# A change to a kernel

A Trainium2 kernel in raw Bass. Each change is traced through the code before it is run; then its result is given, and at the end why.

## The inputs

From the reference program:

~~~python
kernel_name = 'mk_conv_seq_d2_conv_nhwc512_r2_5fb94e'
~~~

The reference program's inputs, by name, type and shape:

~~~text
x: float32 [4, 32, 32, 256]
L0_conv_ln_g: float32 [256]
L0_conv_ln_b: float32 [256]
L0_conv_wq: float32 [256, 256]
L0_conv_bq: float32 [256]
L0_conv_wv: float32 [256, 256]
L0_conv_bv: float32 [256]
L0_conv_dw_w: float32 [256, 1, 7, 7]
L0_conv_dw_b: float32 [256]
L0_conv_pw_w: float32 [2, 256, 1, 1]
L0_conv_mq_w: float32 [256, 256]
L0_conv_mq_b: float32 [256]
L0_conv_mk_w: float32 [256, 256]
L0_conv_mk_b: float32 [256]
L0_conv_mv_w: float32 [256, 256]
L0_conv_mv_b: float32 [256]
L0_conv_mo_w: float32 [256, 256]
L0_conv_mo_b: float32 [256]
L0_conv_mlp_w: float32 [256, 256]
L0_conv_mlp_b: float32 [256]
L1_conv_w_theta: float32 [256, 32]
L1_conv_b_theta: float32 [32]
L1_conv_w_phi: float32 [256, 32]
L1_conv_b_phi: float32 [32]
L1_conv_w_g: float32 [256, 128]
L1_conv_b_g: float32 [128]
L1_conv_w_o: float32 [128, 256]
L1_conv_b_o: float32 [256]
L1_conv_sigma: float32 []
~~~

## The kernel

This version passes the check below. Parts that the changes do not touch are left out, as marked.

~~~python
from contextlib import ExitStack
import numpy as np
import concourse.bass as bass
from concourse import mybir
F32 = mybir.dt.float32
F32R = mybir.dt.float32r
I32 = mybir.dt.int32
ALU = mybir.AluOpType
ACT = mybir.ActivationFunctionType
AX = mybir.AxisListType
P = 128
B, H, W, C = 4, 32, 32, 256
HW = H * W
NT = HW // P
CB = C // P
R, KS = 2, 7
HG_, WG_ = H // R, W // R
S_ = HG_ * WG_
# ... lines 19 to 22 left out
NJ = HW // C
# ... lines 24 to 28 left out
UNITS = NHG * NJ
STEPS = UNITS + 3
NEWTON = 3
RSQRT_STEPS = 3 + 3 * NEWTON
# ... lines 33 to 40 left out
K_M32 = K_YP + NT
K_N = K_M32 + 32
def shape_constants():
    k = np.zeros((P, K_N), np.float32)
    p = np.arange(P)
    k[:, K_ID:K_ID + P] = np.eye(P)
    ref_x = (np.arange(WG_, dtype=np.float32) + np.float32(0.5)) * np.float32(2.0 / WG_) - np.float32(1.0)
    ref_y = (np.arange(HG_, dtype=np.float32) + np.float32(0.5)) * np.float32(2.0 / HG_) - np.float32(1.0)
    k[:, K_REF:K_REF + S_] = np.repeat(ref_x, HG_)[None]
    k[:, K_REF + S_:K_REF + 2 * S_] = np.tile(ref_y, WG_)[None]
    k[:, K_XP] = -(p % W)
    for t in range(NT):
        k[:, K_YP + t] = -((P // W) * t + p // W)
# ... lines 54 to 67 stand in the diff
        self.uses = {key: n for n, key in enumerate(uses)}
        assert len(self.uses) == len(uses)
    def full(self, b, key):
        return b * len(self.uses) + (self.uses[key] + 2)
    def empty(self, b, key):
        return b * len(self.uses) + (self.uses[key] + 1)
    def done(self, b, key):
        return b * len(self.uses) + (self.uses[key] + 2)
class Use:
    def __init__(self, tile, filled, drained, before):
        self.tile, self.filled, self.drained = tile, filled, drained
        self.empty = before + 1
        self.full = before + 2
        self.done = before + 2
class Ring:
    def __init__(self, tiles, filled, drained, first, body, last, held=None):
        self.filled, self.drained = filled, drained
        self.tiles = tiles
        self.bank, holds, k = {}, {}, 0
        for key, _ in body:
            holds = {bank: until for bank, until in holds.items() if until != key}
            while k in holds:
                k = (k + 1) % len(tiles)
            self.bank[key] = k
            if key in (held or {}):
                holds[k] = held[key]
            k = (k + 1) % len(tiles)
        self.segments = {"first": first, "body": body, "last": last}
        self.delta = dict(body)
    def count(self, segment, k, until=None):
        order = self.segments[segment]
        return sum(self.bank[key] == k for key, _ in (order if until is None else order[:order.index(until)]))
    def turns_before(self, turn, k):
        if isinstance(turn, int) and turn == 0:
            return 0
        return (turn - 1) * self.count("body", k) + self.count("first", k)
    def make(self, k, before):
        return Use(self.tiles[k], self.filled[k], self.drained[k], before)
    def use(self, key, image):
        k = self.bank[key]
        turn, delta = image - self.delta[key], self.delta[key]
        if isinstance(image, int):
# ... lines 110 to 113 left out
            segment = "first" if turn == 0 else "last" if turn == B - 1 else "body"
# ... lines 115 to 117 left out
    def previous(self, key, image):
        k = self.bank[key]
        if isinstance(image, int):
            return self.make(k, -1) if image == 0 else self.use(key, image - 1)
        entry = (key, self.delta[key])
        after = min(self.count(segment, k) - self.count(segment, k, entry) for segment in ("first", "body")
                    if entry in self.segments[segment])
        return self.make(k, self.turns_before(image - self.delta[key], k) - after)
def build(nc, a, out):
    x_rows = a["x"].rearrange("b h w c -> b (h w) c")
    out_rows = out.rearrange("b h w c -> b (h w) c")
    ctx = ExitStack()
    with ctx:
        def sb(name, shape, dt=F32):
            return ctx.enter_context(nc.sbuf_tensor(name, shape, dt))
        def sem(name):
            return ctx.enter_context(nc.semaphore(name))
# ... lines 135 to 137 left out
        wq = sb("wq", [P, CB, C])
        w_qh = sb("w_qh", [P, CB, C])
        w_kh = sb("w_kh", [P, CB, C])
        w_vh = sb("w_vh", [P, CB, C])
        mo = sb("mo", [P, CB, C])
        mlp = sb("mlp", [P, CB, C])
        w_tp = sb("w_tp", [P, CB, 2 * C8])
        w_g = sb("w_g", [P, CB, C2])
# ... lines 146 to 161 left out
        pw_all = sb("pw_all", [P, CB, 2, P])
        conv_w = sb("conv_w", [P, 8, 2, KS, 32])
        ones = sb("ones", [P, 32])
        xa = sb("xa", [P, NT, C])
        xln = sb("xln", [P, NT, C])
        hat = xln
        qpad = sb("qpad", [P, CB, 2, PLANE, PADW])
        cstack = sb("cstack", [P, 4, CROWS, PADW])
        gel = sb("gel", [P, CB, S_])
        pos = sb("pos", [P, 2, S_])
        hat_x = sb("hat_x", [P, S_])
        samp = sb("samp", [P, CB, C])
# ... lines 174 to 179 left out
        st1 = sb("st1", [P, NT, 6])
        mv1 = sb("mv1", [P, NT, 2])
        rs1 = sb("rs1", [P, 4, NT])
        k_st = sb("k_st", [P, HQ, NHG, S_], F32R)
        q_st = sb("q_st", [P, NH, HW], F32R)
        vh = sb("vh", [P, 2, C])
# ... lines 186 to 193 left out
        xb = sb("xb", [P, 2, NJ, C])
        z = sb("z", [P, 2, NJ, C])
        zn = sb("zn", [P, 2, NJ, C])
        mid = zn
        st2 = sb("st2", [P, NT, 6])
        mv2 = sb("mv2", [P, NT, 2])
        rs2 = sb("rs2", [P, 4, NT])
        zt = sb("zt", [P, CB, HW])
# ... lines 202 to 206 left out
        rd1 = sb("rd1", [P, NT])
# ... lines 208 to 218 left out
        mvb_all = zt[:, 1, 0:C]
        vec_rows = zt[0:N_ROWS, 1, C:C + 3 * P].rearrange("p (n c) -> p n c", n=3)
        dw_g = zt[:, 1, 640:640 + 16 * KS].rearrange("p (k h x) -> p k h x", k=8, h=2)
        ps_s = ctx.enter_context(nc.psum_tensor("ps_s", [P, 4, S_], F32))
        ps_t = ctx.enter_context(nc.psum_tensor("ps_t", [P, 4, S_], F32))
        ps_v = ctx.enter_context(nc.psum_tensor("ps_v", [P, 2, S_], F32))
        ps_d = [ctx.enter_context(nc.psum_tensor(f"ps_d{k}", [P, 2, S_], F32)) for k in range(3)]
        two = range(2)
# ... lines 227 to 233 stand in the diff
                    5: [("g", lh) for lh in two], 6: [("gt",)], 7: [("mxt1", lh) for lh in two],
                    10: [("ag", lh) for lh in two] + [("den",)] + [("o", cb, jp) for cb in two for jp in two]}
        def keyed(keys, delta):
            return [(key, delta) for key in keys]
        def in_turn(l1, front):
            order = keyed(l1_order[-1] if l1 else [], -1)
            for s in range(STEPS):
                order += keyed([("mxt", s - 1)] if 1 <= s <= UNITS else [], 0)
                if l1 and s == 3:
                    order += keyed(l1_order[s], -1)
                if front:
                    for cb in range(CB):
                        order += keyed(qimg[cb] if s == QIMG_AT[cb] else [], 1)
                        order += keyed([conv[cb]] if s == CONV_AT[cb] else [], 1)
                    order += keyed([("qh", *QUERY_AT[s])] if s in QUERY_AT else [], 1)
                    order += keyed(qh[1] + [("off",)] if s == STEPS - 1 else [], 1)
                if l1 and s != 3:
                    order += keyed(l1_order.get(s, []), -1)
            order += keyed([("z", cb, jp) for cb in two for jp in two], 0)
            order += keyed([("samp",)] if front else [], 1)
            order += keyed([("znt", 0, k) for k in range(CB)], 0)
            order += keyed([("kh",), ("vh",)] if front else [], 1)
# ... lines 256 to 258 left out
        s_units = {s: [("s", s, cb) for cb in two] for s in range(UNITS)}
        t_units = {s: [("t", s - 2, pr) for pr in two] for s in range(2, UNITS + 2)}
        s_l1 = {5 + lh: [("s1", lh)] for lh in two}
        t_l1 = {8 + lh: [("t1", lh)] for lh in two}
        l1_last = keyed([key for s in sorted(l1_order) for key in l1_order[s]], 0)
        ring = Ring(ps_d, [sem(f"dense{k}_filled") for k in range(3)], [sem(f"dense{k}_drained") for k in range(3)],
                    keyed(front_order, 0) + in_turn(False, True), in_turn(True, True), in_turn(True, False) + l1_last,
                    held={("conv", 0): ("qh", 0, 0), ("conv", 1): ("qh", 1, 0)})
        use = ring.use
        s_ring, t_ring = [
            Ring([ps], [sem(f"{name}_filled")], [sem(f"{name}_drained")], score_order(units, {}),
                 score_order(units, l1), score_order(units, l1) + keyed([key for n in sorted(l1) for key in l1[n]], 0))
# ... lines 271 to 278 stand in the diff
        setup_dve = sem("setup_copies")
# ... lines 280 to 291 stand in the diff
        conv_in = [signal(f"conv_in{cb}", 4, 16) for cb in range(CB)]
        conv_done = signal("conv_gelu", CB)
        pos_step = signal("pos_step", 3)
        hat_dist = signal("hat_dist", 1 + NT)
        hat_relu = signal("hat_relu", 2)
        hat_done = signal("hat_done", 1)
        k_hi_done = signal("k_hi_done", 1)
        k_in = signal("k_in", 3, 16, credit=True)
        q_hi_done = signal("q_hi_done", NHG * 2)
        q_in = [signal(f"q_in{hg}", 3, 16, credit=True) for hg in range(NHG)]
        max_hi = signal("max_hi", UNITS)
        max_split = signal("max_split", UNITS, credit=True)
        max_in = [signal(f"max_in{k}", UNITS // 2, 16, credit=True) for k in range(2)]
# ... lines 305 to 308 left out
        ln2_stat = signal("ln2_stat", NT, credit=True)
        ln2_aggr = signal("ln2_aggr", NT)
        rsqrt2 = signal("rsqrt2", RSQRT_STEPS, credit=True)
        zn_done = signal("zn_done", NT)
        gelu_done = signal("mlp_gelu", 4)
        y_done = signal("y_done", 2, credit=True)
# ... lines 315 to 320 left out
        max1_split = signal("max1_split", 2, credit=True)
        max1_in = [signal(f"max1_in{k}", 1, 16, credit=True) for k in range(2)]
        rd1_step = signal("rd1_step", 2)
        out_stored = signal("out_stored", 1, 16, credit=True)
        class Loads:
            def __init__(self, name):
                self.sem, self.pairs = sem(name), []
# ... lines 328 to 333 left out
            def start(self, sp):
                for dst, src in self.pairs:
                    sp.dma_start(dst, src).then_inc(self.sem, 16)
            def wait(self, eng):
                eng.wait_ge(self.sem, 16 * len(self.pairs))
        for_q, for_norm, for_conv, for_fused, for_rest = [
            Loads(f"loaded_for_{name}") for name in ("q", "norm", "conv", "fused", "rest")]
        for_q.add(consts[:], a["shape_constants"])
        for_q.add_matrix(wq[:], a["L0_conv_wq"])
# ... lines 343 to 346 left out
        for at, name in ((0, "bq"), (2, "bv"), (4, "mq_b"), (6, "mk_b"), (8, "ln_g"), (10, "ln_b"), (12, "dw_b")):
            for_conv.add(vec_rows[at:at + 2, 0, :], a["L0_conv_" + name].rearrange("(t p) -> t p", p=P))
        for_conv.add(vec_rows[14:18, 0, :], a["L0_conv_pw_w"].rearrange("o (t p) h w -> (o t) (h w p)", p=P))
        for at, name in ((18, "b_theta"), (19, "b_phi")):
            for_conv.add(vec_rows[at:at + 1, 0, 0:C8], a["L1_conv_" + name].rearrange("(a p) -> a p", a=1))
        for_conv.add(vec_rows[20:21, 0, :], a["L1_conv_b_g"].rearrange("(a p) -> a p", a=1))
        dw = a["L0_conv_dw_w"].rearrange("(b c k) o h w -> c b k (o h) w", b=CB, k=4)
        for dy in range(KS):
            hi, g = divmod(dy, 4)
            for cb in range(CB):
# ... lines 357 to 362 left out
        for_rest.add_matrix(mo[:], a["L0_conv_mo_w"])
        for_rest.add_to_all_rows(mob_all[:], a["L0_conv_mo_b"])
        for_rest.add_matrix(mlp[:], a["L0_conv_mlp_w"])
        for_rest.add_to_all_rows(mlpb_all[:], a["L0_conv_mlp_b"])
        for_rest.add_matrix(w_tp[:, :, 0:C8], a["L1_conv_w_theta"])
        for_rest.add_matrix(w_tp[:, :, C8:2 * C8], a["L1_conv_w_phi"])
        for_rest.add_matrix(w_g[:], a["L1_conv_w_g"])
        for_rest.add(w_o[:], a["L1_conv_w_o"])
        for_rest.add_to_all_rows(bo_all[:], a["L1_conv_b_o"])
        for_rest.add(sigma[:], a["L1_conv_sigma"].rearrange("(a c) -> a c", a=1).broadcast_to([P, 1]))
        gates = {n: sem(f"gate_{n}") for n in ("sp", "dve", "pool")}
        def gate(eng, name):
            eng.sem_inc(gates[name], 1)
        def conv_tile(b, cb):
            if isinstance(b, int) and b == 0 and cb:
# ... lines 378 to 384 left out
        def _(sp):
# ... lines 386 to 393 left out
            def load_a(b):
                sp.wait_ge(xln_ready.sem, xln_ready.before(b, 2))
                gate(sp, "sp")
                k = ring.previous(("samp",), b)
                sp.wait_ge(k.drained, k.done)
                gate(sp, "sp")
                sp.dma_start(xa[:], x_rows[b].rearrange("(t p) c -> p t c", p=P)).then_inc(xa_in.sem, 16)
            def load_b(b):
# ... lines 402 to 407 left out
                sp.dma_start(xb[:], x_rows[b].rearrange("(k p j) c -> p k j c", k=2, j=NJ)).then_inc(xb_in.sem, 16)
            def stack_conv(b, cb):
                for jp in range(2):
                    k = use(("qimg", cb, jp), b)
                    sp.wait_ge(k.drained, k.done)
                    gate(sp, "sp")
                if isinstance(b, int) and b == 0:
                    pass
                elif cb:
                    k = use(("conv", 0), b)
# ... lines 418 to 427 left out
            def stack_q(b, hg):
                for jp in range(2):
                    k = use(("qh", hg, jp), b)
                    sp.wait_ge(k.drained, k.done)
                    gate(sp, "sp")
                if not (isinstance(b, int) and b == 0):
                    k = t_ring.use(("t", hg * NJ + NJ - 1, 1), b - 1)
# ... lines 435 to 440 left out
            def stack_k(b):
                k = use(("kh",), b)
# ... lines 443 to 447 left out
            def max_row(b, u):
                hg, j = divmod(u, NJ)
# ... lines 450 to 461 left out
            def store(b):
# ... lines 463 to 467 left out
                sp.dma_start(out_rows[b].rearrange("(k p j) c -> p k j c", k=2, j=NJ), z[:]).then_inc(out_stored.sem, 16)
            def turn(pb, b, nb):
                if nb is not None:
                    load_a(nb)
                stack_k(b)
                load_b(b)
                for s in range(STEPS):
                    if 1 <= s <= UNITS:
                        max_row(b, s - 1)
                    if nb is not None and s == CONV_AT[0] - 1:
                        stack_conv(nb, 0)
                    if nb is not None and s == CONV_AT[1] - 1:
                        stack_conv(nb, 1)
                    if pb is not None and s == 7:
                        max_rows1(pb)
                    if nb is not None and s == 8:
                        stack_q(nb, 0)
                if nb is not None:
# ... lines 486 to 500 stand in the diff
            with sp.Fori(1, B - 1) as b:
                turn(b - 1, b, b + 1)
            turn(B - 2, B - 1, None)
            max_rows1(B - 1)
            store(B - 1)
            sp.wait_ge(out_stored.sem, out_stored.at(B - 1, 1))
        @block.tensor
        def _(pe):
            def turn_weights(w, ps):
                for nt in range(2):
                    for kt in range(2):
                        ins = pe.transpose(ps[:, nt, kt * P:(kt + 1) * P], w[:, kt, nt * P:(nt + 1) * P], ident)
                ins.then_inc(setup_pe, 1)
            def multiply_weights(wt, m, ps):
                for kt in range(2):
                    for nt in range(2):
                        ins = pe.matmul(ps[:, kt, :], wt[:, nt, kt * P:(kt + 1) * P], m[:, nt, :],
# ... lines 518 to 525 stand in the diff
                                       ident[0:N_ROWS, 0:N_ROWS])
                ins.then_inc(setup_pe, 1)
            def setup_queries():
                for_fused.wait(pe)
                turn_weights(t_wv, ps_s[:, 2:4, :])
                pe.wait_ge(setup_dve, D_MKP)
                multiply_weights(t_wqt, t_mqp, ps_t[:, 0:2, :])
                for n, (m, bc) in enumerate(((t_mqp, bq_c), (t_mkp, bv_c))):
# ... lines 534 to 538 left out
            def setup_values():
                pe.wait_ge(setup_dve, D_WVT)
                multiply_weights(t_wvt, t_mkp, ps_t[:, 2:4, :])
                multiply_weights(t_wvt, t_mv, ps_s[:, 0:2, :])
                pe.wait_ge(setup_pool, 6)
                for nt in range(2):
                    ins = pe.matmul(ps_s[:, 2, :], t_bv[:, nt, :], t_mv[:, nt, :], start=nt == 0, stop=nt == 1)
                ins.then_inc(setup_pe, 1)
            def open_bank(key, b):
                k = use(key, b)
                pe.wait_ge(k.drained, k.empty)
                return k.tile
            def close_bank(key, b, ins):
                ins.then_inc(use(key, b).filled, 1)
            def read_by(key, b):
                k = use(key, b)
# ... lines 555 to 562 stand in the diff
                        ins = pe.matmul(ps[:, jj, :], xln[:, t, cb * P:(cb + 1) * P], wq[:, kt, :],
                                        start=kt == 0, stop=kt == 1)
                close_bank(("qimg", cb, jp), b, ins)
            def conv_part(b, cb, hi, shifts):
                if hi == 0 and 0 in shifts:
                    open_bank(("conv", cb), b)
                    pe.wait_ge(conv_in[cb].sem, conv_in[cb].at(b, 4))
                ps = use(("conv", cb), b).tile
# ... lines 571 to 576 left out
                if hi == 1 and KS - 1 in shifts:
                    close_bank(("conv", cb), b, ins)
            def offsets(b):
                ps = open_bank(("off",), b)
                pe.wait_ge(conv_done.sem, conv_done.at(b, CB))
                for o in range(2):
                    for kt in range(CB):
                        ins = pe.matmul(ps[:, o, :], pw_all[:, kt, o, :], gel[:, kt, :], start=kt == 0, stop=kt == 1)
                close_bank(("off",), b, ins)
            def queries(b, hg, jp):
                ps = open_bank(("qh", hg, jp), b)
# ... lines 588 to 591 left out
                close_bank(("qh", hg, jp), b, ins)
            def sample(b):
                ps = open_bank(("samp",), b)
                pe.wait_ge(hat_done.sem, hat_done.at(b, 1))
                for st in range(2):
                    for t in range(NT):
                        ins = pe.matmul(ps[:, st, :], hat[:, t, st * P:(st + 1) * P], xa[:, t, :],
                                        start=t == 0, stop=t == NT - 1)
                close_bank(("samp",), b, ins)
            def keys(b):
                ps = open_bank(("kh",), b)
                read_by(("samp",), b)
                for hg in range(NHG):
                    for st in range(2):
                        ins = pe.matmul(ps[:, hg, :], w_kh[:, st, hg * P:(hg + 1) * P], samp[:, st, :],
                                        start=st == 0, stop=st == 1)
                close_bank(("kh",), b, ins)
            def value_rows(b):
                ps = open_bank(("vh",), b)
                for rb in range(2):
                    for st in range(2):
                        ins = pe.matmul(ps[:, rb, :], samp[:, st, rb * P:(rb + 1) * P], w_vh[:, st, :],
                                        start=st == 0, stop=st == 1)
                close_bank(("vh",), b, ins)
            def scores(b, u, cb):
                hg, j = divmod(u, NJ)
# ... lines 618 to 623 left out
                for h in range(HQ):
                    ins = pe.matmul(ps_s[:, h, :], q_st[0:96, hg * HQ + h, j * S_ + cb * P:j * S_ + (cb + 1) * P],
# ... lines 626 to 634 left out
            def shifted(b, u, pr):
                hg, j = divmod(u, NJ)
# ... lines 637 to 646 left out
            def values(b, u):
                hg = u // NJ
# ... lines 649 to 651 left out
                if u == 0:
                    read_by(("vh",), b)
                for den in range(2):
                    for mt in range(2):
                        for h in range(HQ):
                            hh = hg * HQ + h
                            wt = ones[:] if den else vh[:, mt, hh * HD:(hh + 1) * HD]
# ... lines 659 to 671 left out
            def turn_rows(b, cb):
                for kt in range(CB):
                    ps = open_bank(("znt", cb, kt), b)
                    if kt == 0:
                        pe.wait_ge(zn_done.sem, zn_done.at(b, (cb + 1) * NJ))
                    for j in range(NJ):
# ... lines 678 to 680 left out
            def mlp_rows(b, cb):
                for jp in range(2):
# ... lines 683 to 686 left out
                    for jj in range(2):
                        j = 2 * jp + jj
                        for kt in range(CB):
# ... lines 690 to 692 left out
            def turn_output(b, cb):
                for kt in range(CB):
# ... lines 695 to 697 left out
                    for j in range(NJ):
# ... lines 699 to 701 left out
            def project1(b, name, w, m):
                for lh in range(2):
                    ps = open_bank((name, lh), b)
                    for kt in range(CB):
# ... lines 706 to 716 left out
            def scores1(b, lh):
# ... lines 718 to 724 left out
                for n in range(4):
                    ins = pe.matmul(ps_s[:, n, :], th_st[0:96, lh * 512 + n * P:lh * 512 + (n + 1) * P],
# ... lines 727 to 743 left out
            def attend1(b):
# ... lines 745 to 755 left out
                for mt in range(2):
                    for q in range(4):
                        rows = prob1[:, mt].rearrange("p (cb q r j) -> p q cb j r", cb=2, q=4, j=NJ)[:, q]
# ... lines 759 to 790 left out
            def turn(pb, b, nb):
                front = nb is not None
                if pb is not None:
                    l1_step(pb, -1)
                for s in range(STEPS):
# ... lines 796 to 803 left out
                    if pb is not None and s in (0, 1):
                        l1_step(pb, s)
# ... lines 806 to 809 left out
                    if pb is not None and s == 3:
                        l1_step(pb, s)
                    for cb in range(CB):
                        if front and s == QIMG_AT[cb]:
                            q_image(nb, cb, 0)
                            q_image(nb, cb, 1)
                        if front and s in (CONV_AT[cb], CONV_AT[cb] + 1):
                            conv_part(nb, cb, s - CONV_AT[cb], range(4))
                    if pb is not None and s in (5, 6):
                        scores1(pb, s - 5)
                    if pb is not None and s in (8, 9):
                        shifted1(pb, s - 8)
                    for cb in range(CB):
                        if front and s in (CONV_AT[cb], CONV_AT[cb] + 1):
                            conv_part(nb, cb, s - CONV_AT[cb], range(4, KS))
                    if front and s in QUERY_AT:
                        queries(nb, *QUERY_AT[s])
                    if front and s == STEPS - 1:
# ... lines 828 to 830 left out
                    if pb is not None and s not in (0, 1, 3):
                        l1_step(pb, s)
                project(b, 0)
                project(b, 1)
                if front:
                    sample(nb)
                turn_rows(b, 0)
# ... lines 838 to 847 stand in the diff
                conv_part(0, cb, 0, range(KS))
                conv_part(0, cb, 1, range(KS))
            pe.wait_ge(setup_dve, D_QUERY)
            queries(0, 0, 0)
            queries(0, 0, 1)
            pe.wait_ge(setup_pool, 7)
            offsets(0)
# ... lines 855 to 861 left out
            for_rest.wait(pe)
# ... lines 863 to 874 left out
                if s != 5:
                    l1_step(B - 1, s)
        def await_bank(eng, key, b):
            k = use(key, b)
            eng.wait_ge(k.filled, k.full)
            return k.tile
        def drain(ins, key, b):
# ... lines 882 to 892 stand in the diff
                k = use(("conv", cb), b)
                act.wait_ge(k.drained, k.done)
                act.activation(gel[:, cb, :], gel[:, cb, :], ACT.Gelu).then_inc(conv_done.sem, 1)
            def offset_tanh(b):
                ps = await_bank(act, ("off",), b)
                drain(act.activation(pos[:].rearrange("p a s -> p (a s)"), ps[:].rearrange("p a s -> p (a s)"),
                                     ACT.Tanh), ("off",), b)
            def query_hi(b, hg, jp):
                if hg == 0 and jp == 0:
                    act.wait_ge(k_in.sem, k_in.before(b, 3))
                if hg == 1 and jp == 0:
                    k = use(("conv", 1), b)
                    act.wait_ge(k.filled, k.full)
                ps = await_bank(act, ("qh", hg, jp), b)
                act.activation(q_parts[hg][0][:, jp * 512:(jp + 1) * 512], ps[:].rearrange("p a s -> p (a s)"),
                               ACT.Identity, bias=bqh_c[:, hg:hg + 1]).then_inc(q_hi_done.sem, 1)
            def hats(b):
                act.wait_ge(pos_step.sem, pos_step.at(b, 3))
                act.activation(hat_x[:], pos[:, 1, :], ACT.Abs, bias=consts[:, K_XP:K_XP + 1]).then_inc(hat_dist.sem, 1)
                k = use(("qh", 1, 1), b)
                act.wait_ge(k.filled, k.full)
                for t in range(NT):
                    act.activation(hat[:, t, :], pos[:, 0, :], ACT.Abs,
                                   bias=consts[:, K_YP + t:K_YP + t + 1]).then_inc(hat_dist.sem, 1)
                act.wait_ge(hat_dist.sem, hat_dist.at(b, 1))
                act.activation(hat_x[:], hat_x[:], ACT.Relu, bias=1.0, scale=-1.0).then_inc(hat_relu.sem, 1)
                act.wait_ge(hat_dist.sem, hat_dist.at(b, 1 + NT))
                act.activation(hat[:], hat[:], ACT.Relu, bias=1.0, scale=-1.0).then_inc(hat_relu.sem, 1)
            def sampled(b):
                ps = await_bank(act, ("samp",), b)
                drain(act.activation(samp[:], ps[:], ACT.Copy), ("samp",), b)
            def key_hi(b):
                act.wait_ge(q_in[0].sem, q_in[0].at(b, 3))
                ps = await_bank(act, ("kh",), b)
# ... lines 927 to 944 left out
            def norm_turned(b, cb):
                for kt in range(CB):
# ... lines 947 to 956 left out
            def output_turned(b, cb):
                for kt in range(CB):
                    ps = await_bank(act, ("yt", cb, kt), b)
                    drain(act.activation(
                        zt[:, kt, cb * 512:(cb + 1) * 512].rearrange("p (q j) -> p j q", j=NJ),
# ... lines 962 to 1005 left out
            def turn(pb, b, nb):
                front = nb is not None
                if pb is not None:
                    l1_step(pb, -1)
                for s in range(STEPS):
# ... lines 1011 to 1013 left out
                        exps(b, s - 2)
                    if front and s in QUERY_AT:
                        query_hi(nb, *QUERY_AT[s])
                    if front and s == STEPS - 1:
                        conv_gelu(nb, 0)
                        conv_gelu(nb, 1)
                        query_hi(nb, 1, 0)
# ... lines 1021 to 1027 stand in the diff
                    hats(nb)
                    sampled(nb)
# ... lines 1030 to 1036 stand in the diff
            query_hi(0, 0, 0)
            query_hi(0, 0, 1)
            offset_tanh(0)
            query_hi(0, 1, 0)
            query_hi(0, 1, 1)
            for_q.wait(act)
            hats(0)
            sampled(0)
# ... lines 1045 to 1052 left out
        def _(dve):
# ... lines 1054 to 1057 left out
            def setup_orders():
                for_conv.wait(dve)
                setup_copy(vec_rows[:, 1, :].rearrange("r (d h) -> r d h", h=HQ),
                           vec_rows[:, 0, :].rearrange("r (h d) -> r d h", h=HQ))
                setup_copy(vec_rows[:, 2, :].rearrange("r (k c) -> r k c", k=4),
                           vec_rows[:, 0, :].rearrange("r (c k) -> r k c", k=4))
                dve.wait_ge(setup_pe, 1)
                setup_copy(t_wqt, ps_s[:, 0:2, :])
# ... lines 1066 to 1068 left out
            def setup_queries():
                for_fused.wait(dve)
# ... lines 1071 to 1074 left out
                setup_copy(t_wvt, ps_s[:, 2:4, :])
# ... lines 1076 to 1080 left out
            def setup_values():
# ... lines 1082 to 1084 left out
                setup_copy(w_vh[:], ps_s[:, 0:2, :])
                dve.wait_ge(setup_pe, 8)
                dve.tensor_tensor(bvh_all[:], ps_s[:, 2, :], mvb_all[:], ALU.add).then_inc(setup_dve, 1)
            def rsqrt(sig, b, first, var, w):
                y, t, v = w[:, 1], w[:, 2], w[:, 3]
                n = [first]
                def step(ins):
                    ins.then_inc(sig.sem, 1)
                    n[0] += 1
                    dve.wait_ge(sig.sem, sig.at(b, n[0]))
                step(dve.tensor_scalar(v, var, EPS, None, ALU.add))
                step(dve.tensor_scalar(t.bitcast(I32), v.bitcast(I32), 1, None, ALU.logical_shift_right))
                step(dve.tensor_scalar(y.bitcast(I32), t.bitcast(I32), -1.0, float(0x5F3759DF), ALU.mult, ALU.add))
                for _ in range(NEWTON):
# ... lines 1099 to 1118 stand in the diff
                dve.tensor_tensor(part, part, over_rows(lng_all, NJ), ALU.mult).then_inc(ln1_scaled.sem, 1)
# ... lines 1120 to 1126 stand in the diff
                        gate(dve, "dve")
                ps = await_bank(dve, ("qimg", cb, jp), b)
                drain(dve.tensor_tensor(
                    qpad[:, cb, :, 8 * jp + 2:8 * jp + 10, KS // 2:KS // 2 + W],
                    ps[:].rearrange("p a (r q x) -> p q (a r) x", q=2, x=W),
                    bq_all[:].rearrange("p a (r q x) -> p q (a r) x", q=2, x=W), ALU.add), ("qimg", cb, jp), b)
            def query_lo(b, hg, jp):
                ps = await_bank(dve, ("qh", hg, jp), b)
                hi, lo = [part[:, jp * 512:(jp + 1) * 512] for part in q_parts[hg]]
                dve.wait_ge(q_hi_done.sem, q_hi_done.at(b, 2 * hg + jp + 1))
                drain(dve.scalar_tensor_tensor(lo, ps[:].rearrange("p a s -> p (a s)"), bqh_c[:, hg:hg + 1],
                                               hi.bitcast(F32), ALU.add, ALU.subtract), ("qh", hg, jp), b)
            def conv_out(b, cb):
                ps = await_bank(dve, ("conv", cb), b)
                drain(dve.tensor_scalar(gel[:, cb, :], ps[:, 0, :], dwb_c[:, cb:cb + 1], None, ALU.add), ("conv", cb), b)
            def positions(b):
                k = use(("off",), b)
# ... lines 1144 to 1147 left out
                dve.tensor_scalar(flat, flat, 1.0, float(H // R) / 2.0, ALU.add, ALU.mult).then_inc(pos_step.sem, 1)
                dve.wait_ge(pos_step.sem, pos_step.at(b, 2))
                dve.tensor_scalar(flat, flat, 1.0, 0.5 * (W - 1), ALU.add, ALU.mult).then_inc(pos_step.sem, 1)
            def hats(b):
                dve.wait_ge(hat_relu.sem, hat_relu.at(b, 2))
                dve.tensor_tensor(hat[:], hat[:], hat_x[:].rearrange("p (a s) -> p a s", a=1).broadcast_to([P, NT, S_]),
                                  ALU.mult).then_inc(hat_done.sem, 1)
            def key_lo(b):
                ps = await_bank(dve, ("kh",), b)
# ... lines 1157 to 1160 left out
                drain(ins, ("kh",), b)
            def value_rows(b):
                ps = await_bank(dve, ("vh",), b)
                drain(dve.tensor_tensor(vh[:], ps[:], over_rows(bvh_all, 2), ALU.add), ("vh",), b)
            def maxima(b, u, cb):
# ... lines 1166 to 1171 left out
                dve.tensor_reduce(mx[:, cb, :], ps_s[:], AX.X, ALU.max).then_inc(k.drained, 1)
# ... lines 1173 to 1190 left out
            def normalise(b, u):
                hg, j = divmod(u, NJ)
# ... lines 1193 to 1195 left out
                dve.tensor_tensor(att[:, hg, j * S_:(j + 1) * S_], ps_v[:, 0, :], rden[:],
                                  ALU.mult).then_inc(v_bank.drained, 1)
            def residual(b, blocks):
# ... lines 1199 to 1207 left out
                for cb in blocks:
                    for jp in range(2):
                        k = use(("z", cb, jp), b)
                        dve.wait_ge(k.drained, k.done)
                        for jj in range(2):
                            n = cb * NJ + 2 * jp + jj
                            dve.bn_stats(st2[:, n, :], z[:, cb, 2 * jp + jj, :]).then_inc(ln2_stat.sem, 1)
            def residual_norm(b, blocks):
                first, last = blocks[0] * NJ, (blocks[-1] + 1) * NJ
                dve.wait_ge(ln2_stat.sem, ln2_stat.at(b, last))
                gate(dve, "dve")
                for n in range(first, last):
                    dve.bn_aggr(mv2[:, n, :], st2[:, n, :]).then_inc(ln2_aggr.sem, 1)
                dve.wait_ge(ln2_aggr.sem, ln2_aggr.at(b, last))
                rsqrt(rsqrt2, b, RSQRT_STEPS * (blocks[0] > 0), mv2[:, first:last, 1], rs2[:, :, first:last])
                dve.wait_ge(y_done.sem, y_done.before(b, 2))
                for n in range(first, last):
                    cb, j = divmod(n, NJ)
                    dve.tensor_scalar(zn[:, cb, j, :], z[:, cb, j, :], mv2[:, n, 0:1], rs2[:, 1, n:n + 1],
                                      ALU.subtract, ALU.mult).then_inc(zn_done.sem, 1)
# ... lines 1228 to 1266 left out
            def maxima1(b, lh):
# ... lines 1268 to 1270 left out
                dve.tensor_reduce(mx1[:, lh, :], ps_s[:], AX.X, ALU.max).then_inc(k.drained, 1)
# ... lines 1272 to 1278 left out
            def result(b):
                ps = await_bank(dve, ("den",), b)
                beside = b if isinstance(b, int) and b == B - 1 else b + 1
# ... lines 1282 to 1287 left out
                dve.tensor_scalar(rd1[:], rd1[:], sigma[:], None, ALU.mult).then_inc(rd1_step.sem, 1)
                dve.wait_ge(rd1_step.sem, rd1_step.at(b, 2))
                for cb in range(2):
                    dve.wait_ge(ybo_done.sem, ybo_done.at(b, cb + 1))
                    for jp in range(2):
                        ps = await_bank(dve, ("o", cb, jp), b)
                        for jj in range(2):
                            j = 2 * jp + jj
                            n = cb * NJ + j
                            ins = dve.scalar_tensor_tensor(z[:, cb, j, :], ps[:, jj, :], rd1[:, n:n + 1],
                                                           z[:, cb, j, :], ALU.mult, ALU.add)
# ... lines 1299 to 1305 left out
                    theta_phi(b)
                if s in (5, 6):
                    maxima1(b, s - 5)
                if s == 5:
                    g_rows(b)
                if s == 10:
                    result(b)
# ... lines 1313 to 1319 stand in the diff
                    if s < UNITS:
                        maxima(b, s, 0)
                    if s >= 3:
                        denominators(b, s - 3)
                    if pb is not None and s == 1:
                        l1_step(pb, s)
                    if s < UNITS:
                        maxima(b, s, 1)
                        split_maxima(b, s)
# ... lines 1329 to 1335 stand in the diff
                        if s in (1, 2):
                            row_norm(nb, s - 1)
                        for cb in range(CB):
                            if s == QIMG_AT[cb]:
                                q_image(nb, cb, 0)
                                q_image(nb, cb, 1)
                            if s == CONV_AT[cb] + 1:
                                conv_out(nb, cb)
                        if s in QUERY_AT:
                            query_lo(nb, *QUERY_AT[s])
                        if s == STEPS - 1:
                            query_lo(nb, 1, 0)
                            query_lo(nb, 1, 1)
# ... lines 1349 to 1380 stand in the diff
            conv_out(0, 1)
            query_lo(0, 0, 0)
            query_lo(0, 0, 1)
            positions(0)
            query_lo(0, 1, 0)
            query_lo(0, 1, 1)
            setup_values()
            dve.wait_ge(setup_dve, D_ALL)
            hats(0)
            key_lo(0)
            value_rows(0)
            for_rest.wait(dve)
# ... lines 1393 to 1399 left out
        def _(pool):
# ... lines 1401 to 1404 left out
            for_conv.wait(pool)
            for_q.wait(pool)
            pool.tensor_tensor(
# ... lines 1408 to 1410 left out
                ALU.mult).then_inc(setup_pool, 1)
            pool.wait_ge(setup_dve, D_COLS)
            pool.tensor_copy(t_bv, bv_c.rearrange("p (t a) -> p t a", a=1).broadcast_to([P, 2, P])).then_inc(setup_pool, 1)
            pool.tensor_copy(pw_all[:].rearrange("p t o c -> p o t c"),
                             pw_c.rearrange("p (o t a) -> p o t a", o=2, a=1).broadcast_to([P, 2, CB, P])
                             ).then_inc(setup_pool, 1)
            for_rest.wait(pool)
            pool.tensor_scalar(bo_all[:], bo_all[:], sigma[:], None, ALU.mult).then_inc(setup_pool, 1)
# ... lines 1419 to 1425 left out
            def outputs(b):
# ... lines 1427 to 1429 left out
                for cb in range(2):
                    for kt in range(CB):
# ... lines 1432 to 1434 left out
                    pool.tensor_tensor(z[:, cb], z[:, cb], over_rows(bo_all, NJ), ALU.add).then_inc(ybo_done.sem, 1)
            def turn(pb, b):
                if pb is not None:
                    outputs(pb)
                for u in range(UNITS):
                    spread(b, u)
                    if u in (3, 5):
# ... lines 1442 to 1444 left out
                        pool.tensor_tensor(half, half, over_rows(mob_all, NJ), ALU.add).then_inc(xb_biased.sem, 1)
# ... lines 1446 to 1472 left out
~~~

## The check

Each version is built for the chip and then run in the instruction-level simulator with its race detector on. The run must end, and the outputs must be finite and agree with the reference within bounds. A version can fail by a data race, a semaphore race, a deadlock, NaN or inf, wrong values, a read of memory that it has not written, or a refusal by the build. The simulator fills memory that was never written with NaN and refuses most reads of bytes that still belong to an earlier tile.

## Change 1, to the kernel above

~~~diff
--- before.py
+++ after.py
@@ -54,14 +54,15 @@
     k[:, K_M32:K_M32 + 32] = (p[:, None] % 32 == np.arange(32)[None])
     return k
 class Signal:
-    def __init__(self, sem, per, unit=1, credit=False):
-        self.sem, self.per, self.unit = sem, per, unit
+    def __init__(self, sem, per, unit=1, credit=False, more=0):
+        self.sem, self.per, self.unit, self.more = sem, per, unit, more * unit
         self.start = per * unit if credit else 0
     def at(self, b, n):
-        return b * (self.per * self.unit) + (self.start + n * self.unit)
+        more = 0 if isinstance(b, int) and b == 0 else self.more
+        return b * (self.per * self.unit) + (self.start + more + n * self.unit)
     def before(self, b, n):
         assert self.start and n >= 1
-        return b * (self.per * self.unit) + (self.start + (n - self.per) * self.unit)
+        return self.at(b, n - self.per)
 class Bank:
     def __init__(self, filled, drained, uses):
         self.filled, self.drained = filled, drained
@@ -227,7 +228,7 @@
         qimg = [[("qimg", cb, jp) for jp in two] for cb in range(CB)]
         qh = [[("qh", hg, jp) for jp in two] for hg in range(NHG)]
         conv = [("conv", cb) for cb in range(CB)]
-        front_order = qimg[0] + qimg[1] + conv + qh[0] + [("off",)] + qh[1] + [("samp",), ("kh",), ("vh",)]
+        front_order = [qimg[cb][jp] for jp in two for cb in range(CB)] + conv + qh[0] + [("off",)] + qh[1] + [("samp",), ("kh",), ("vh",)]
         l1_order = {-1: [("mlp", 0, jp) for jp in two],
                     0: [("znt", 1, k) for k in range(CB)], 1: [("mlp", 1, jp) for jp in two],
                     2: [("yt", cb, k) for cb in two for k in range(CB)], 3: [("tp", lh) for lh in two],
@@ -271,8 +272,8 @@
             for ps, name, units, l1 in ((ps_s, "scores", s_units, s_l1), (ps_t, "shifted", t_units, t_l1))]
         v_bank = Bank(sem("values_filled"), sem("values_drained"), list(range(UNITS)))
         signals = []
-        def signal(name, per, unit=1, credit=False):
-            s = Signal(sem(name), per, unit, credit)
+        def signal(name, per, unit=1, credit=False, more=0):
+            s = Signal(sem(name), per, unit, credit, more)
             signals.append(s)
             return s
         setup_pe = sem("setup_products")
@@ -280,12 +281,12 @@
         setup_pool = sem("setup_fills")
         minus_rows = sem("minus_rows")
         D_ORDERS, D_WQT, D_COLS, D_MKP, D_WVT, D_QUERY, D_ALL = 2, 3, 4, 6, 7, 10, 13
-        xa_in = signal("xa_in", 1, 16)
+        xa_in = signal("xa_in", 1, 16, more=1)
         xb_in = signal("xb_in", 1, 16)
         xb_biased = signal("xb_biased", 2)
         ln1_stat = signal("ln1_stat", NT, credit=True)
         ln1_aggr = signal("ln1_aggr", NT)
-        rsqrt1 = signal("rsqrt1", RSQRT_STEPS + 1, credit=True)
+        rsqrt1 = signal("rsqrt1", RSQRT_STEPS + 1, credit=True, more=RSQRT_STEPS + 1)
         ln1_norm = signal("ln1_norm", NT)
         ln1_scaled = signal("ln1_scaled", 2)
         xln_ready = signal("xln_ready", 2, credit=True)
@@ -486,15 +487,17 @@
                     stack_q(nb, 1)
                 if pb is not None:
                     store(pb)
+            halves = x_rows[0].rearrange("(t p) c -> p t c", p=P)
+            sp.dma_start(xa[:, 0:NJ, :], halves[:, 0:NJ, :]).then_inc(xa_in.sem, 16)
             for_q.start(sp)
-            load_a(0)
+            sp.dma_start(xa[:, NJ:NT, :], halves[:, NJ:NT, :]).then_inc(xa_in.sem, 16)
             for_norm.start(sp)
             sp.wait_ge(setup_pool, 2)
             for_conv.start(sp)
             for_fused.start(sp)
-            for_rest.start(sp)
             stack_conv(0, 0)
             stack_conv(0, 1)
+            for_rest.start(sp)
             stack_q(0, 0)
             stack_q(0, 1)
             turn(None, 0, 1)
@@ -518,8 +521,6 @@
                                         start=nt == 0, stop=nt == 1)
                 ins.then_inc(setup_pe, 1)
             def setup_vectors():
-                for_q.wait(pe)
-                turn_weights(wq, ps_s[:, 0:2, :])
                 pe.wait_ge(setup_dve, D_ORDERS)
                 for n in range(3):
                     ins = pe.transpose(ps_v[:, 0, 32 * n:32 * n + N_ROWS], vec_rows[:, n, :],
@@ -555,8 +556,7 @@
                 pe.wait_ge(k.drained, k.done)
             def q_image(b, cb, jp):
                 ps = open_bank(("qimg", cb, jp), b)
-                if cb == 0:
-                    pe.wait_ge(xln_ready.sem, xln_ready.at(b, jp + 1))
+                pe.wait_ge(xln_ready.sem, xln_ready.at(b, jp + 1))
                 for jj in range(2):
                     for kt in range(2):
                         t = 4 * jp + 2 * jj + kt
@@ -838,10 +838,12 @@
                 if front:
                     keys(nb)
                     value_rows(nb)
+            for_q.wait(pe)
+            turn_weights(wq, ps_s[:, 0:2, :])
+            for jp in range(2):
+                for cb in range(CB):
+                    q_image(0, cb, jp)
             setup_vectors()
-            for cb in range(CB):
-                q_image(0, cb, 0)
-                q_image(0, cb, 1)
             setup_queries()
             pe.wait_ge(setup_pool, 5)
             for cb in range(CB):
@@ -882,11 +884,11 @@
             ins.then_inc(use(key, b).drained, 1)
         @block.scalar
         def _(act):
-            def row_norm(b):
-                act.wait_ge(rsqrt1.sem, rsqrt1.at(b, RSQRT_STEPS + 1))
+            def row_norm(b, tiles, steps):
+                act.wait_ge(rsqrt1.sem, rsqrt1.at(b, steps))
                 k = ring.previous(("samp",), b)
                 act.wait_ge(k.drained, k.done)
-                for t in range(NT):
+                for t in tiles:
                     act.activation(xln[:, t, :], xa[:, t, :], ACT.Identity, bias=rs1[:, 0, t:t + 1],
                                    scale=rs1[:, 1, t:t + 1]).then_inc(ln1_norm.sem, 1)
             def conv_gelu(b, cb):
@@ -1021,7 +1023,7 @@
                         query_hi(nb, 1, 1)
                         offset_tanh(nb)
                     if front and s == 1:
-                        row_norm(nb)
+                        row_norm(nb, range(NT), RSQRT_STEPS + 1)
                     if pb is not None:
                         l1_step(pb, s)
                 if front:
@@ -1030,7 +1032,8 @@
                 norm_turned(b, 0)
                 if front:
                     key_hi(nb)
-            row_norm(0)
+            row_norm(0, range(NJ), RSQRT_STEPS + 1)
+            row_norm(0, range(NJ, NT), 2 * (RSQRT_STEPS + 1))
             conv_gelu(0, 0)
             conv_gelu(0, 1)
             act.wait_ge(setup_dve, D_QUERY)
@@ -1099,20 +1102,21 @@
                     step(dve.tensor_tensor(t, y, y, ALU.mult))
                     step(dve.scalar_tensor_tensor(t, t, -0.5, v, ALU.mult, ALU.mult))
                     step(dve.scalar_tensor_tensor(y, t, 1.5, y, ALU.add, ALU.mult))
-            def row_stats(b):
-                dve.wait_ge(xa_in.sem, xa_in.at(b, 1))
+            def row_stats(b, tiles, loads):
+                dve.wait_ge(xa_in.sem, xa_in.at(b, loads))
                 dve.wait_ge(xln_ready.sem, xln_ready.before(b, 2))
-                for t in range(NT):
+                for t in tiles:
                     dve.bn_stats(st1[:, t, :], xa[:, t, :]).then_inc(ln1_stat.sem, 1)
-            def row_deviation(b):
-                dve.wait_ge(ln1_stat.sem, ln1_stat.at(b, NT))
+            def row_deviation(b, tiles, steps):
+                first, last = tiles[0], tiles[-1] + 1
+                dve.wait_ge(ln1_stat.sem, ln1_stat.at(b, last))
                 gate(dve, "dve")
-                for t in range(NT):
+                for t in tiles:
                     dve.bn_aggr(mv1[:, t, :], st1[:, t, :]).then_inc(ln1_aggr.sem, 1)
-                dve.wait_ge(ln1_aggr.sem, ln1_aggr.at(b, NT))
-                rsqrt(rsqrt1, b, 0, mv1[:, :, 1], rs1)
-                dve.scalar_tensor_tensor(rs1[:, 0], mv1[:, :, 0], -1.0, rs1[:, 1], ALU.mult,
-                                         ALU.mult).then_inc(rsqrt1.sem, 1)
+                dve.wait_ge(ln1_aggr.sem, ln1_aggr.at(b, last))
+                rsqrt(rsqrt1, b, steps, mv1[:, first:last, 1], rs1[:, :, first:last])
+                dve.scalar_tensor_tensor(rs1[:, 0, first:last], mv1[:, first:last, 0], -1.0, rs1[:, 1, first:last],
+                                         ALU.mult, ALU.mult).then_inc(rsqrt1.sem, 1)
             def row_norm(b, half):
                 part = xln[:, half * NJ:(half + 1) * NJ, :]
                 dve.wait_ge(ln1_norm.sem, ln1_norm.at(b, (half + 1) * NJ))
@@ -1120,7 +1124,7 @@
                 dve.wait_ge(ln1_scaled.sem, ln1_scaled.at(b, half + 1))
                 dve.tensor_tensor(part, part, over_rows(lnb_all, NJ), ALU.add).then_inc(xln_ready.sem, 1)
             def q_image(b, cb, jp):
-                if jp == 0:
+                if jp == 0 and not (isinstance(b, int) and b == 0):
                     for c in range(CB):
                         k = ring.previous(("conv", c), b)
                         dve.wait_ge(k.filled, k.full)
@@ -1313,7 +1317,7 @@
             def turn(pb, b, nb):
                 front = nb is not None
                 if front:
-                    row_stats(nb)
+                    row_stats(nb, range(NT), 1)
                 if pb is not None:
                     l1_step(pb, -1)
                 for s in range(STEPS):
@@ -1329,7 +1333,7 @@
                     if s >= 3:
                         normalise(b, s - 3)
                     if front and s == 0:
-                        row_deviation(nb)
+                        row_deviation(nb, range(NT), 0)
                     if pb is not None and s in (3, 6):
                         l1_step(pb, s)
                     if front:
@@ -1349,32 +1353,31 @@
                             positions(nb)
                     if pb is not None and s not in (1, 3, 6):
                         l1_step(pb, s)
-                if pb is not None and front:
+                if front:
                     hats(nb)
-                if front:
                     residual(b, (0, 1))
                     residual_norm(b, (0, 1))
                 else:
                     for cb in range(2):
                         residual(b, (cb,))
                         residual_norm(b, (cb,))
-                if pb is None:
-                    hats(nb)
                 if front:
                     key_lo(nb)
                     value_rows(nb)
-            row_stats(0)
-            row_deviation(0)
+            row_stats(0, range(NJ), 1)
+            row_deviation(0, range(NJ), 0)
+            row_stats(0, range(NJ, NT), 2)
             for_norm.wait(dve)
             row_norm(0, 0)
-            row_norm(0, 1)
-            setup_orders()
+            row_deviation(0, range(NJ, NT), RSQRT_STEPS + 1)
             dve.wait_ge(setup_pool, 3)
             q_image(0, 0, 0)
+            q_image(0, 1, 0)
+            row_norm(0, 1)
             q_image(0, 0, 1)
+            q_image(0, 1, 1)
+            setup_orders()
             setup_columns()
-            q_image(0, 1, 0)
-            q_image(0, 1, 1)
             setup_queries()
             dve.wait_ge(setup_dve, D_QUERY)
             conv_out(0, 0)
~~~

### Trace

1. Hunks in order.
 - `Signal`: gains `more`. `at` adds it for every image but a literal 0, and `before` becomes `at(b, n - per)`.
 - `front_order`: the qimg keys become jp-outer.
 - `signal(...)`: passes `more` on.
 - `xa_in`: more=1 (16 counts). `rsqrt1`: more=RSQRT_STEPS+1.
 - SP setup: `load_a(0)` becomes two DMAs, `xa[:, 0:NJ]` and `xa[:, NJ:NT]`, both on `xa_in.sem`. `for_rest.start` moves behind `stack_conv`.
 - PE: the wq transposes leave `setup_vectors` and go first. `q_image` waits on xln_ready for both cb. The q_image(0) calls become jp-outer and come before `setup_vectors`.
 - ACT: `row_norm` takes tiles and steps, and is called twice for image 0.
 - DVE: `row_stats` and `row_deviation` take tile ranges. `q_image` drops its conv waits for image 0. `hats(nb)` always comes before `residual`. The setup is reordered.

2. Arithmetic of `Signal`. NT = 1024/128 = 8. NJ = HW // C = 4. RSQRT_STEPS = 3 + 9 = 12, so `rsqrt1` has per 13, start 13, more 13.
 - Image 0: `at(0,13)` = 26 and `at(0,26)` = 39. Two runs of 13 on a credit of 13 end at 39.
 - Image 1: `at(1,1)` = 13+13+13+1 = 40, which is the next increment.
 - `before` for an image 1: `at(1, n-per)` = start + more + n. With n = per that is image 0's end.
 - For signals with more=0 the formula equals the old one. The counts agree.

3. `rsqrt1` waits. Within `rsqrt`, `step` increments and then waits on `sig.at(b, n[0])`, with n running 1..12 and then 14..25. The 13th and 26th increments come from the closing `scalar_tensor_tensor`. All come from the Vector engine, whose queue the Trainium skill calls strict FIFO. The closing instruction reads `rs1[:, 1, first:last]` after the wait on step 12 (or 25). ACT's first call waits 26 and reads `rs1` columns 0..3. The second run writes columns 4..7. Disjoint; closed.

4. `ln1_stat` and `ln1_aggr`. The DVE order is stats 0..3, deviation 0..3, stats 4..7, `row_norm(0,0)`, deviation 4..7. `ln1_stat.at(0, last)` uses last = 4 and then 8, matching increments that so far number exactly 4 and 8. `ln1_norm.at(0,4)` comes from ACT tiles 0..3, which need only the first deviation. `row_norm(0,1)` needs ACT tiles 4..7, which need the second deviation, issued earlier. No cycle.

5. `xa_in`. It is `signal("xa_in", 1, 16, more=1)` with no credit, so start is 0. SP issues:
 `sp.dma_start(xa[:, 0:NJ, :], ...).then_inc(xa_in.sem, 16)`, then `for_q.start(sp)`, then `sp.dma_start(xa[:, NJ:NT, :], ...).then_inc(xa_in.sem, 16)`.
 `Loads.start` is only `dma_start` calls, so SP waits for nothing between the two. Both are in flight on one semaphore, which ends at 32.

6. Question: can DVE's wait for the first half be met by something else? `row_stats(0, range(NJ), 1)` waits `xa_in.at(0, 1)` = 16 and then runs `bn_stats` on `xa[:, 0..3, :]`. The Trainium skill's page on DMA says a DMA's 16 counts come from engines that finish independently. It also says that with two DMAs in flight on one semaphore, a wait for the first multiple of 16 can pass before the first DMA has landed, because the second one's early completions fill the count; it asks for one semaphore per transfer in flight.
 Example: 12 counts of the first and 4 of the second make 16 while four engines' partitions of tiles 0..3 are still unwritten. The two loads sharing the SP queue does not help, since that page says completion is not FIFO per issuing engine.

7. Question: does another wait close it? Before that `bn_stats` DVE has `xln_ready.before(0, 2)` = 0*2 + 2 + (2-2) = 2, the credit alone, so it orders nothing. `row_stats` and `row_deviation` are the first calls in DVE's setup that touch `xa`, and `for_norm.wait` comes later. Nothing separates the increments. The suspicion stands: a wait at 16 that increments of two unordered DMAs can meet.

8. Contrast with the other shared DMA semaphores. `Loads.wait` waits for `16 * len(self.pairs)`, the full total. PE waits `conv_in[cb].at(b, 4)`, all four. `q_in` and `max_in` have one semaphore per hg or per k. The new 16-of-32 wait is a different form. The second wait, `at(0, 2)` = 32, is a full total. Image 1's `at(1,1)` = 16+16+16 = 48, also a full total: `load_a(1)` waits `xln_ready.before(1, 2)`, image 0's end, which follows from both halves having been read.

9. Ring order. PE calls q_image (0,0), (1,0), (0,1), (1,1) as (cb, jp). DVE drains in the same order, and so lists `front_order`. Banks come from `body` and are unchanged. `count("first", k, until)` follows the list, so per-bank counts match execution. The body's order (by cb) still matches `in_turn`.

10. Removed waits in DVE `q_image` for image 0. `ring.previous(key, 0)` makes Use(before=-1) with full = 1, below the first real full of 2. Such a wait held only on the initial credit, so nothing is lost. `load_a(0)`'s two waits are of the same trivial kind.

11. Deadlock check of the setup. DVE's `q_image` waits setup_pool 3, which needs only Pool's first three memsets. SP starts `for_conv` after setup_pool 2, before `stack_conv`. PE's wq transposes need only `for_q`, and DVE's `setup_orders` wait on setup_pe 1 follows. `stack_conv(0, ·)` needs the qimg drains, which need nothing from `for_rest` in the printed lines. Pool's `for_rest.wait` sits after its bv and pw copies. No cycle appears; SP lines 418 to 427 are left out.

12. `hats(nb)` before `residual` for the first turn. DVE waits `hat_relu.at(b,2)`, from ACT's `hats(nb)`, which needs `pos_step` and qh(1,1) filled. Both are issued in the step loop, ahead of `residual`. This is the order that turns with `pb` already use. No new cycle.

13. Weighing. Counts, ring order and setup order close. The one open fault is the 16-of-32 wait on `xa_in`, present in the program whatever the schedule. Its consequence would be `bn_stats` reading `xa` bytes not yet landed, but the root is the semaphore: one wait satisfiable by different DMAs' increments. The forecast is a semaphore race on `xa_in`, with a data race on `xa` as the second candidate.

Verdict before the run: it fails with a semaphore race (chance of passing: 10 in 100).

### Result

The version failed with a semaphore race.

~~~text
SemaphoreRace: DVE (I-3480) waits for semaphore $116 xa_in >= 16, which can be met by SP (I-80) (incremented it to 16) and also by SP (I-83) (incremented it to 32): on hardware the wait may pass after either.
~~~

## Trying a fix

Steps 5 to 7 found it. SP (I-80) and SP (I-83) are the loads of `xa[:, 0:NJ]` and `xa[:, NJ:NT]`, and DVE (I-3480) is the wait of `row_stats(0, range(NJ), 1)` for 16. The first half needs its own semaphore; an SP wait between them would end their overlap.

~~~diff
--- before.py
+++ after.py
@@ -282,5 +282,6 @@
         minus_rows = sem("minus_rows")
         D_ORDERS, D_WQT, D_COLS, D_MKP, D_WVT, D_QUERY, D_ALL = 2, 3, 4, 6, 7, 10, 13
-        xa_in = signal("xa_in", 1, 16, more=1)
+        xa_first = Signal(sem("xa_first"), 1, 16)
+        xa_in = signal("xa_in", 1, 16)
         xb_in = signal("xb_in", 1, 16)
         xb_biased = signal("xb_biased", 2)
@@ -489,5 +490,5 @@
                     store(pb)
             halves = x_rows[0].rearrange("(t p) c -> p t c", p=P)
-            sp.dma_start(xa[:, 0:NJ, :], halves[:, 0:NJ, :]).then_inc(xa_in.sem, 16)
+            sp.dma_start(xa[:, 0:NJ, :], halves[:, 0:NJ, :]).then_inc(xa_first.sem, 16)
             for_q.start(sp)
             sp.dma_start(xa[:, NJ:NT, :], halves[:, NJ:NT, :]).then_inc(xa_in.sem, 16)
@@ -1103,6 +1104,6 @@
                     step(dve.scalar_tensor_tensor(t, t, -0.5, v, ALU.mult, ALU.mult))
                     step(dve.scalar_tensor_tensor(y, t, 1.5, y, ALU.add, ALU.mult))
-            def row_stats(b, tiles, loads):
-                dve.wait_ge(xa_in.sem, xa_in.at(b, loads))
+            def row_stats(b, tiles, loaded):
+                dve.wait_ge(loaded.sem, loaded.at(b, 1))
                 dve.wait_ge(xln_ready.sem, xln_ready.before(b, 2))
                 for t in tiles:
@@ -1318,5 +1319,5 @@
                 front = nb is not None
                 if front:
-                    row_stats(nb, range(NT), 1)
+                    row_stats(nb, range(NT), xa_in)
                 if pb is not None:
                     l1_step(pb, -1)
@@ -1365,7 +1366,7 @@
                     key_lo(nb)
                     value_rows(nb)
-            row_stats(0, range(NJ), 1)
+            row_stats(0, range(NJ), xa_first)
             row_deviation(0, range(NJ), 0)
-            row_stats(0, range(NJ, NT), 2)
+            row_stats(0, range(NJ, NT), xa_in)
             for_norm.wait(dve)
             row_norm(0, 0)
~~~

Each half now has a wait for 16 that only its own load can meet. `xa_in` returns to one load per image: 16 for image 0, 32 for image 1, whose `load_a` still follows both reads through `xln_ready`. `xa_first` is used once and stays out of `signals`. The risks are one more semaphore in the total, and a fault in the reordered setup, some of whose lines are left out, that the first message hid. Neither is visible in the printed code. Chance of passing: 80 in 100.

The patched version passed the check.

The run confirms that two semaphores, each waited at 16, remove the race; the patched version was not run on a chip. The patch cures the fault. It keeps both halves in flight together and the split statistics, takes one further semaphore, and gives up the use of `more` by `xa_in`; `rsqrt1` still uses it. The printed code shows no other place to mend. The reordered setup passed only as a whole, so no hunk of it is proven alone.

## Why change 1 failed

The deciding rule comes from the Trainium skill on DMA: a DMA's 16 counts come from engines that finish independently, so counts of a second DMA in flight can fill a threshold before the first has landed. A chip is exposed too: `bn_stats` on tiles 0 to 3 could read stale partitions; the skill reports stale reads of this kind on trn2. This kernel on a chip: not run.

The earlier kernel used one load per image on `xa_in`, and `load_a` waits on `xln_ready` before the next.

The trace in hindsight. Steps 5 to 7 decided it, and the cause is the real one.

Step 7 names `row_deviation` among the calls that touch `xa`; the printed function reads only `st1`, `mv1` and `rs1`. The step's conclusion does not depend on it.

Step 11 closed "No cycle appears" partly over left-out lines. The patched version keeps the reordered setup and passes, so in the simulator that setup does not deadlock.

To carry over. When one DMA load is split into several on the same semaphore, check each wait below their full total: unless the later DMA is ordered after that wait, or after all the counts that the wait is meant to count, its counts can fill the wait. Where the parts are to be in flight together and one is read before the others have landed, give that part its own semaphore; otherwise wait for the full total.
